# A change to a kernel

A Trainium2 kernel in Tile for eight cores. Each change is traced through the code before it is run; then its result is given, and at the end why.

## The inputs

From the reference program:

~~~python
kernel_name = 'mk_xattn_ffn_d1_seqx_r4_626ebd'
~~~

The reference program's inputs, by name, type and shape, before any split over the cores:

~~~text
x: bfloat16 [2, 512, 512]
ctx_512: bfloat16 [2, 1024, 128]
L0_xattn_Wq: bfloat16 [2048, 512]
L0_xattn_w_kc_q: bfloat16 [16, 128, 384]
L0_xattn_w_kc_kv: bfloat16 [16, 128, 128]
L0_xattn_W_qr: bfloat16 [16, 384, 64]
L0_xattn_W_kr: bfloat16 [16, 128, 64]
L0_xattn_Wo: bfloat16 [512, 2048]
L0_ffn_gate_w: bfloat16 [2048, 512]
L0_ffn_gate_b: bfloat16 [2048]
L0_ffn_val_w: bfloat16 [2048, 512]
L0_ffn_val_b: bfloat16 [2048]
L0_ffn_out_w: bfloat16 [512, 2048]
L0_ffn_out_b: bfloat16 [512]
~~~

## The kernel

This version passes the check below. Parts that the changes do not touch are left out, as marked.

~~~python
import ml_dtypes
import numpy as np
import concourse.bass as bass
import concourse.tile as tile
from concourse import mybir
from concourse.libnrt import PhysicalAddress, logical_to_physical_core_id
from concourse.kernels.custom_comms.operand import get_peer_info
BF = mybir.dt.bfloat16
F8 = mybir.dt.float8e4
F32 = mybir.dt.float32
OP = mybir.AluOpType
AF = mybir.ActivationFunctionType
AX = mybir.AxisListType
ET = mybir.EngineType
HS = ("core_b", "hbm")
ALL = ("core_a", "core_b", "hbm")
ZLO = 1e-20
ZHI = 1e30
GE = (ET.PE, ET.DVE, ET.Activation, ET.Pool, ET.SP)
MAGIC = 12582912.0
GROUP = [list(range(8))]
def input_shard_spec():
# ... lines 23 to 35 left out
def _q_tables():
    inv = (1.0 / 10000.0 ** (np.arange(0, 384, 2, dtype=np.float32) / np.float32(384))).astype(np.float32)
    f = np.arange(512, dtype=np.float32)[:, None] * inv[None, :]
    sin = np.repeat(np.sin(f), 2, axis=-1).T
    cos = np.repeat(np.cos(f), 2, axis=-1).T
    sp = np.concatenate([sin[192:], -sin[:192]], axis=0)
    t = np.stack([cos.reshape(3, 128, 512), sp.reshape(3, 128, 512)])
    return np.ascontiguousarray(t.transpose(2, 1, 0, 3)).astype(ml_dtypes.bfloat16)
def _kv_tables():
    inv = (1.0 / 10000.0 ** (np.arange(0, 128, 2, dtype=np.float32) / np.float32(128))).astype(np.float32)
    f = np.arange(1024, dtype=np.float32)[:, None] * inv[None, :]
    sin = np.repeat(np.sin(f), 2, axis=-1)
    cos = np.repeat(np.cos(f), 2, axis=-1)
    sg = np.concatenate([-sin[:, :64], sin[:, 64:]], axis=1)
    t = np.stack([cos, sg]).reshape(2, 128, 8, 128)
    return np.ascontiguousarray(t.transpose(1, 0, 2, 3)).astype(ml_dtypes.bfloat16)
def _route(arm, r):
    lg = arm.logical - arm.logical % 8 + r
    pa = PhysicalAddress.from_phys(logical_to_physical_core_id(lg, arm.node_id_4), node_id=arm.node_id_4)
    return get_peer_info(arm.pa, pa)
def _some_engines(mask, n, start):
    bits = [i for i in range(16) if mask >> i & 1]
    return sum(1 << bits[(start + k) % len(bits)] for k in range(n))
def kernel(tc: tile.TileContext, ins: dict, outs: list) -> None:
    nc = tc.nc
    V, A, T, G, SP = nc.vector, nc.scalar, nc.tensor, nc.gpsimd, nc.sync
# ... lines 62 to 65 left out
    with (
        tc.tile_pool(name="w", bufs=1) as W,
        tc.tile_pool(name="work", bufs=2) as K,
        tc.tile_pool(name="ptp", bufs=4) as PTP,
        tc.tile_pool(name="ps_s", bufs=3, space=bass.MemoryType.PSUM) as PS,
        tc.tile_pool(name="ps_a", bufs=1, space=bass.MemoryType.PSUM) as PA,
        tc.tile_pool(name="ps_c", bufs=3, space=bass.MemoryType.PSUM) as PC,
        tc.manual_schedule(engines={ET.PE, ET.DVE, ET.Activation, ET.SP, ET.Pool}),
    ):
        xt = W.tile([128, 4, 512], BF, name="xt", tag="e6")
        xr = ins["x"][0, :, :].rearrange("(t p) d -> p t d", p=128)
        ident = W.tile([128, 128], BF, name="ident")
        wq = W.tile([128, 4, 512], BF, name="wq", tag="e7")
        wqs = ins["L0_xattn_Wq"][:, :].rearrange("(h p) d -> p h d", p=128)
        wqr = W.tile([128, 4, 3, 64], BF, name="wqr")
        wkr = W.tile([128, 4, 64], BF, name="wkr")
        wkcq = W.tile([128, 4, 384], BF, name="wkcq", tag="e9")
        wkcqs = ins["L0_xattn_w_kc_q"][:, :, :].rearrange("h k q -> k h q")
        ctx = W.tile([128, 8, 128], BF, name="ctx")
        kvtab = W.tile([128, 2, 8, 128], BF, name="kvtab_s", tag="e8")
        qtab = W.tile([128, 3, 2, 512], BF, name="qtab_s", tag="e1")
        SP.dma_start(out=xt[:, 0, :], in_=xr[:, 0, :])
        A.dma_start(out=xt[:, 1, :], in_=xr[:, 1, :])
        SP.dma_start(out=wq[:, 0, :], in_=wqs[:, 0, :])
        A.dma_start(out=ident[:], in_=ident_d[:])
        SP.dma_start(out=xt[:, 2, :], in_=xr[:, 2, :])
        A.dma_start(out=xt[:, 3, :], in_=xr[:, 3, :])
# ... lines 93 to 101 left out
        wgv = W.tile([128, 2, 2, 512], BF, name="wgv", tag="e2")
        for i, n in enumerate(("L0_ffn_gate_w", "L0_ffn_val_w")):
            SP.dma_start(out=wgv[:, i, :, :], in_=ins[n][:, :].rearrange("(j p) d -> p j d", p=128))
        wout = W.tile([128, 4, 256], BF, name="wout")
        SP.dma_start(out=wout[:], in_=ins["L0_ffn_out_w"][:, :].rearrange("(o p) h -> p o h", p=128))
        wkv = W.tile([128, 4, 128], BF, name="wkv")
        SP.dma_start(out=wkv[:], in_=ins["L0_xattn_w_kc_kv"][:, :, :].rearrange("h k d -> k h d"))
        wo = W.tile([128, 4, 512], BF, name="wo")
# ... lines 110 to 112 left out
        xown = W.tile([128, 512], BF, name="xown")
        SP.dma_start(out=xown[:], in_=ins["x"][0, bass.ds(grp * 128, 128), :])
        gbr = W.tile([2, 2048], BF, name="gbr")
        vb = W.tile([128, 2048], BF, name="vb")
        ob = W.tile([128, 512], BF, name="ob")
# ... lines 118 to 120 left out
        negh = W.tile([128, 4], F32, name="negh")
        V.memset(negh[:], -0.5)
        onesf = W.tile([128, 128], F32, name="onesf")
        V.memset(onesf[:], 1.0)
        c128 = W.tile([128, 1], F32, name="c128")
        V.memset(c128[:], 128.0 / 127.0)
        wz = W.tile([128, 512], BF, name="wz")
        V.memset(wz[:], 0.0)
        kvr = W.tile([128, 8, 136], BF, name="kvr")
        G.memset(kvr[:, :, 128:129], 1.0)
        dum = W.tile([128, 1], F32, name="dum")
        A.activation(out=dum[:], in_=negh[:, 0:1], func=AF.Exp)
        def psc(dt=F32):
            return PC.tile([128, 512] if dt == F32 else [128, 1024], dt, tag="c", name="psc")
        def warm(n, m=512, pool=None):
            if pool is None:
                wp = PA.tile([128, 512], F32, tag="av", name="wp")
            else:
                wp = PS.tile([128, 512], F32, tag="sc", name="wp")
            for _ in range(n):
                T.matmul(wp[:, 0:m], lhsT=wz[:, 0:128], rhs=wz[:, 0:m], start=True, stop=True)
        def a4(ap, a=4):
            return ap.rearrange("p (a b) -> p a b", a=a)
        def ecopy(eng, dst, srct):
            if eng is A:
                A.copy(out=dst, in_=srct)
            else:
                V.tensor_copy(out=dst, in_=srct)
        wqc = W.tile([128, 4, 512], BF, name="wqc", tag="e5")
        wqm = W.tile([128, 4], F32, name="wqm")
        wqT = W.tile([128, 4, 512], BF, name="wqT")
        wqrT = W.tile([128, 2, 448], BF, name="wqrT")
        wkrT = W.tile([128, 2, 128], BF, name="wkrT")
        wfold = W.tile([128, 4, 6, 128], BF, name="wfold")
        woT = W.tile([128, 4, 512], BF, name="woT")
        vo = W.tile([128, 2052], BF, name="vo")
        wom = W.tile([128, 4], F32, name="wom")
        wob = W.tile([128, 4], BF, name="wob")
        starts = [0, 128, 256, 192, 320, 64]
        def wq_tr(h, eng=None):
            pt = psc(BF)
            for d in range(4):
                T.transpose(pt[:, d * 128 : (d + 1) * 128], wqc[:, h, d * 128 : (d + 1) * 128], ident[:])
            if eng is V:
                V.tensor_copy(out=wqT[:, :, h * 128 : (h + 1) * 128], in_=a4(pt[:, 0:512]))
            else:
                A.copy(out=wqT[:, :, h * 128 : (h + 1) * 128], in_=a4(pt[:, 0:512]))
        def rope_tr(p, eng):
            pt = psc(BF)
            for c in range(3):
                for j in range(2):
                    T.transpose(
                        pt[64 * j : 64 * j + 64, c * 128 : (c + 1) * 128], wqr[:, 2 * p + j, c, :], ident[:]
                    )
            T.transpose(
                pt[:, 384:512], wkr[:, 2 * p : 2 * p + 2, :].rearrange("p h r -> p (h r)"), ident[:]
            )
            ecopy(eng, wqrT[:, p, 0:384].rearrange("p (a c) -> p c a", c=3), a4(pt[:, 0:384], 3))
            ecopy(eng, wkrT[:, p, :], pt[:, 384:512])
            V.tensor_copy(out=wqrT[:, p, 384:448], in_=wqrT[:, p, 0:64])
        def fold(h, eng):
            lo = 64 * (h % 2)
            for part in range(2):
                pf = psc()
                for c in range(3):
                    s0 = starts[part * 3 + c]
                    T.matmul(
                        pf[:, c * 128 : (c + 1) * 128],
                        lhsT=wqrT[lo : lo + 64, h // 2, s0 : s0 + 128],
                        rhs=wkrT[lo : lo + 64, h // 2, :], start=True, stop=True,
                    )
                dst = wfold[:, h, part * 3 : part * 3 + 3, :]
                if eng is A:
                    A.copy(out=dst, in_=a4(pf[:, 0:384], 3))
                else:
                    V.tensor_copy(out=dst, in_=a4(pf[:, 0:384], 3))
        def vo_tr(h):
            pt = psc(BF)
            for o in range(4):
                T.transpose(pt[:, o * 128 : (o + 1) * 128], wo[:, o, h * 128 : (h + 1) * 128], ident[:])
            hs = slice(h, h + 1)
            A.activation(out=woT[:, h, :], in_=pt[:, 0:512], func=AF.Identity, accum_out=wom[:, hs])
            V.tensor_scalar(out=wob[:, hs], in0=wom[:, hs], scalar1=1.0 / 512, scalar2=None, op0=OP.mult)
            V.tensor_scalar(out=wom[:, hs], in0=wom[:, hs], scalar1=-1.0 / 512, scalar2=None, op0=OP.mult)
            V.tensor_scalar(out=woT[:, h, :], in0=woT[:, h, :], scalar1=wom[:, hs], scalar2=None, op0=OP.add)
        def vo_mm(h, eng):
            pf = psc()
            T.matmul(pf[:], lhsT=wkv[:, h, :], rhs=woT[:, h, :], start=True, stop=True)
            ecopy(eng, vo[:, h * 512 : (h + 1) * 512], pf[:])
        def vo_mean():
            pf = psc()
            for h in range(4):
                T.matmul(pf[:, h : h + 1], lhsT=wkv[:, h, :], rhs=wob[:, h : h + 1], start=True, stop=True)
            V.tensor_copy(out=vo[:, 2048:2052], in_=pf[:, 0:4])
        mvx = W.tile([128, 2], F32, name="mvx")
        ones2 = W.tile([2, 512], BF, name="ones2")
        nmT = W.tile([2, 128], BF, name="nmT")
        nm2 = W.tile([128, 2], BF, name="nm2")
        def x_stat():
            st = K.tile([128, 6], F32, name="st")
            V.bn_stats(out=st[:], in_=xown[:])
            V.bn_aggr(out=mvx[:], in_=st[:])
            V.tensor_scalar(out=nm2[:, 0:1], in0=mvx[:, 0:1], scalar1=-1.0, scalar2=None, op0=OP.mult)
            V.scalar_tensor_tensor(
                out=nm2[:, 1:2], in0=mvx[:, 0:1], scalar=-1.0, in1=nm2[:, 0:1], op0=OP.mult, op1=OP.subtract
            )
        def fall_zero():
            for f in range(2):
                G.memset(fall[f][:], 0.0)
        def x_row():
            pn = psc(BF)
            T.transpose(pn[0:2, 0:128], nm2[:], ident[:])
            V.tensor_copy(out=nmT[:], in_=pn[0:2, 0:128])
        lnT = W.tile([128, 4, 512], BF, name="lnT", tag="f1")
        qpT = W.tile([128, 4, 512], BF, name="qpT")
        st_q = {}
        def qhk(h):
            pq = psc()
            for d in range(4):
                T.matmul(
                    pq[:], lhsT=wqT[:, d, h * 128 : (h + 1) * 128], rhs=lnT[:, d, :], start=d == 0, stop=d == 3
                )
            qT = K.tile([128, 512], BF, name="qT")
            A.copy(out=qT[:], in_=pq[:])
            st_q["qT"] = qT
            st_q["u"] = K.tile([128, 3, 2, 512], BF, name="u")
        def qbig(h, c):
            pb = psc()
            T.matmul(pb[:], lhsT=wkcq[:, h, c * 128 : (c + 1) * 128], rhs=st_q["qT"][:], start=True, stop=True)
            qb = K.tile([128, 512], BF, name="qb", tag="qT" if c == 2 else "qb")
            A.copy(out=qb[:], in_=pb[:])
            for k in range(2):
                V.tensor_tensor(out=st_q["u"][:, c, k, :], in0=qb[:], in1=qtab[:, c, k, :], op=OP.mult)
        def qrot(h, cs):
            if 0 in cs:
                st_q["pq2"] = psc()
            pq2 = st_q["pq2"]
            for c in cs:
                for k in range(2):
                    T.matmul(
                        pq2[:], lhsT=wfold[:, h, k * 3 + c, :], rhs=st_q["u"][:, c, k, :],
                        start=k + c == 0, stop=k + c == 3,
                    )
            if 2 in cs:
                V.tensor_tensor(out=qpT[:, h, :], in0=pq2[:], in1=rbc[:], op=OP.mult)
        mv = W.tile([128, 4, 2], F32, name="mv")
        ve = W.tile([128, 4], F32, name="ve")
        rstd = W.tile([128, 4], F32, name="rstd")
        rbc = W.tile([128, 512], F32, name="rbc")
        def ln_stats(t):
            st = K.tile([128, 6], F32, name="st")
            V.bn_stats(out=st[:], in_=xt[:, t, :])
            V.bn_aggr(out=mv[:, t, :], in_=st[:])
        def ln_rstd():
            V.tensor_scalar(out=ve[:], in0=mv[:, :, 1], scalar1=1e-5, scalar2=None, op0=OP.add)
            G.tensor_tensor(out=rstd[:], in0=ve[:], in1=negh[:], op=OP.pow)
        rhl = W.tile([128, 2, 4], BF, name="rhl")
        def ln_split():
            V.tensor_copy(out=rhl[:, 0, :], in_=rstd[:])
            V.tensor_tensor(out=rhl[:, 1, :], in0=rstd[:], in1=rhl[:, 0, :], op=OP.subtract)
        def ln_bcast():
            pr = psc()
            for t in range(4):
                for k in range(2):
                    T.matmul(
                        pr[:, t * 128 : (t + 1) * 128], lhsT=rhl[:, k, t : t + 1].broadcast_to([128, 128]),
                        rhs=ident[:], start=k == 0, stop=k == 1,
                    )
            A.copy(out=rbc[:], in_=pr[:])
        def x_tr(t):
            pt = psc(BF)
            for d in range(4):
                T.transpose(pt[:, d * 128 : (d + 1) * 128], xt[:, t, d * 128 : (d + 1) * 128], ident[:])
            A.copy(out=lnT[:, :, t * 128 : (t + 1) * 128], in_=a4(pt[:, 0:512]))
        pq0 = PS.tile([128, 512], F32, tag="sc", name="pq0")
        def qhk0(t):
            for d in range(4):
                T.matmul(
                    pq0[:, t * 128 : (t + 1) * 128], lhsT=wqT[:, d, 0:128], rhs=lnT[:, d, t * 128 : (t + 1) * 128],
                    start=d == 0, stop=d == 3,
                )
        ln_stats(0)
        ln_stats(1)
        stw = K.tile([128, 6], F32, name="st")
        mvw = W.tile([128, 2], F32, name="mvw")
        V.bn_stats(out=stw[:], in_=wq[:, 0, :])
        V.bn_aggr(out=mvw[:], in_=stw[:])
        V.tensor_scalar(out=wqc[:, 0, :], in0=wq[:, 0, :], scalar1=mvw[:, 0:1], scalar2=None, op0=OP.subtract)
# ... lines 309 to 311 left out
        kt = W.tile([128, 8, 128], BF, name="kt")
        kc = W.tile([128, 8, 128], BF, name="kc")
        G.tensor_tensor(out=kt[:, :, 0:64], in0=ctx[:, :, 64:128], in1=kvtab[:, 1, :, 0:64], op=OP.mult)
        fall = [W.tile([128, 8, 256], BF, name="fall%d" % f) for f in range(2)]
        warm(6)
        x_tr(0)
        x_tr(1)
        warm(1)
        x_tr(2)
        wq_tr(0)
        x_tr(3)
        warm(1)
        for t in range(4):
            qhk0(t)
        st_q["qT"] = K.tile([128, 512], BF, name="qT")
        st_q["u"] = K.tile([128, 3, 2, 512], BF, name="u")
        A.copy(out=st_q["qT"][:], in_=pq0[:])
        V.tensor_tensor(out=kt[:, :, 64:128], in0=ctx[:, :, 0:64], in1=kvtab[:, 1, :, 64:128], op=OP.mult)
        V.tensor_tensor(out=kc[:], in0=ctx[:], in1=kvtab[:, 0, :, :], op=OP.mult)
        ln_split()
        rope_tr(0, A)
        warm(1)
        V.tensor_tensor(out=kvr[:, :, 0:128], in0=kc[:], in1=kt[:], op=OP.add)
        kvrT = W.tile([128, 1024], BF, name="kvrT")
# ... lines 336 to 339 left out
        pk = PS.tile([128, 1024], BF, tag="sc", name="pk")
        for b in range(8):
            T.transpose(pk[:, b * 128 : (b + 1) * 128], kvr[:, b, 0:128], ident[:])
        A.copy(out=kvrT[:, 0:512], in_=pk[:, 0:512])
        ln_bcast()
        qrot(0, (0, 1))
        qrot(0, (2,))
        A.copy(out=kvrT[:, 512:1024], in_=pk[:, 512:1024])
        rope_tr(1, A)
        def wq_center(h):
            junk = K.tile([128, 1024], BF, name="junk", tag="ka")
            A.activation(out=junk[:, 0:512], in_=wq[:, h, :], func=AF.Identity, accum_out=wqm[:, h : h + 1])
            eng = V if h == 1 else G
            eng.tensor_scalar(
                out=wqm[:, h : h + 1], in0=wqm[:, h : h + 1], scalar1=1.0 / 512, scalar2=None, op0=OP.mult
            )
            eng.tensor_scalar(
                out=wqc[:, h, :], in0=wq[:, h, :], scalar1=wqm[:, h : h + 1], scalar2=None, op0=OP.subtract
            )
        wq_center(1)
        G.memset(ones2[:], 1.0)
        wsrc = (wgv[:, 0, :, :], wgv[:, 1, :, :], wout[:, :, :])
        asum = W.tile([128, 3], F32, name="asum")
        hp = W.tile([128, 3], F32, name="hp")
        hn = W.tile([128, 3], F32, name="hn")
        gsc = W.tile([128, 3], F32, name="gsc")
        wgvT = W.tile([128, 2, 4, 256], BF, name="wgvT")
        woutT = W.tile([128, 2, 512], BF, name="woutT")
        wgvA = [W.tile([128, 8, 4, 256], BF, name="wgvA%d" % i) for i in range(2)]
        woutA = W.tile([128, 8, 2, 512], BF, name="woutA")
        def gam_sum(i, eng):
            if eng is A:
                junk = K.tile([128, 1024], BF, name="junk", tag="ka")
                A.activation(
                    out=junk[:], in_=wsrc[i].rearrange("p a b -> p (a b)"), func=AF.Abs,
                    accum_out=asum[:, i : i + 1],
                )
                return
            V.tensor_reduce(
                out=asum[:, i : i + 1], in_=wsrc[i].rearrange("p a b -> p (a b)"), axis=AX.X, op=OP.add,
                apply_absolute_value=True,
            )
        gall = W.tile([16, 8, 3], F32, name="gall")
        def gam_send():
            pg = psc()
            T.matmul(pg[0:16, 0:3], lhsT=onesf[:, 0:16], rhs=asum[:], start=True, stop=True)
            gs = W.tile([16, 3], F32, name="gs")
            V.tensor_copy(out=gs[:], in_=pg[0:16, 0:3])
            with tc.collective(replica_groups=GROUP, shared_outs=[gall[:]], sems=1) as cc:
                inc = cc.remote_dma_broadcast_einops(
                    gall[:], gs[:], remote_sem=cc.sems[0], repeat="R p f -> S p R f"
                )
                cc.wait_inc(cc.sems[0], inc, acquire=[gall[:]])
        def gam_get():
            pg2 = psc()
            T.matmul(
                pg2[:, 0:24], lhsT=onesf[0:16, :], rhs=gall[:].rearrange("p a b -> p (a b)"), start=True, stop=True
            )
            gam = W.tile([128, 3], F32, name="gam")
            V.tensor_reduce(out=gam[:], in_=pg2[:, 0:24].rearrange("p (r f) -> p f r", f=3), axis=AX.X, op=OP.add)
            V.tensor_scalar(
                out=gam[:], in0=gam[:], scalar1=1.0 / (16 * 2048 * 512), scalar2=1e-5, op0=OP.mult, op1=OP.max
            )
            V.tensor_scalar(out=hp[:], in0=gam[:], scalar1=0.5, scalar2=None, op0=OP.mult)
            V.tensor_scalar(out=hn[:], in0=gam[:], scalar1=-0.5, scalar2=None, op0=OP.mult)
            V.tensor_scalar(out=gsc[:], in0=gam[:], scalar1=1.0 / 127.0, scalar2=None, op0=OP.mult)
        st_w = {}
        def tern_q(i):
            sf = wsrc[i].rearrange("p a b -> p (a b)")
            lo = K.tile([128, 1024], BF, name="tlo", tag="ka")
            hi = K.tile([128, 1024], BF, name="thi", tag="kc")
            qw = K.tile([128, 1024], BF, name="qw", tag="kb")
            V.tensor_scalar(out=lo[:], in0=sf, scalar1=hn[:, i : i + 1], scalar2=None, op0=OP.is_lt)
            V.tensor_scalar(out=hi[:], in0=sf, scalar1=hp[:, i : i + 1], scalar2=None, op0=OP.is_gt)
            V.tensor_tensor(out=qw[:], in0=hi[:], in1=lo[:], op=OP.subtract)
            st_w[i] = qw
        def tern_t(i, eng):
            qw = st_w[i]
            pt = psc(BF)
            if i < 2:
                for d in range(4):
                    for j in range(2):
                        T.transpose(
                            pt[:, d * 256 + j * 128 : d * 256 + (j + 1) * 128],
                            qw[:, j * 512 + d * 128 : j * 512 + (d + 1) * 128], ident[:],
                        )
                ecopy(eng, wgvT[:, i, :, :].rearrange("p a b -> p (a b)"), pt[:])
            else:
                for j in range(2):
                    for o in range(4):
                        T.transpose(
                            pt[:, j * 512 + o * 128 : j * 512 + (o + 1) * 128],
                            qw[:, o * 256 + j * 128 : o * 256 + (j + 1) * 128], ident[:],
                        )
                st_w["pt2"] = pt
        def tern_e2():
            V.tensor_copy(out=woutT[:].rearrange("p a b -> p (a b)"), in_=st_w["pt2"][:])
        ctxA = W.tile([128, 4, 3, 128], BF, name="ctxA")
        ctxB = W.tile([128, 512], BF, name="ctxB")
        zA = W.tile([128, 3, 4], F32, name="zA")
        st_a = {}
        def S(h, lb):
            sc = PS.tile([128, 512], F32, tag="sc", name="sc")
            T.matmul(sc[:], lhsT=kvrT[:, lb * 128 : (lb + 1) * 128], rhs=qpT[:, h, :], start=True, stop=True)
            pe = PTP.tile([128, 512], BF, name="pe")
            A.activation(out=pe[:], in_=sc[:], func=AF.Exp)
            st_a[lb] = pe
        def AV(h, lb):
            if lb == 0:
                st_a["av"] = PA.tile([128, 4, 256], F32, tag="av", name="av")
            av = st_a["av"]
            for sb in range(4):
                T.matmul(
                    av[:, sb, 0:129], lhsT=st_a[lb][:, sb * 128 : (sb + 1) * 128], rhs=kvr[:, lb, 0:129],
                    start=lb == 0 and sb % 2 == 0, stop=lb == 7 and sb % 2 == 1,
                )
        def norm(h):
            av = st_a["av"]
            rz = K.tile([128, 4], F32, name="rz")
            V.reciprocal(out=rz[:], in_=av[:, :, 128])
            if h == 3:
                guard(av[:, :, 128], 4, "b")
            cn = K.tile([128, 4, 128], BF, name="cn")
            for f in range(2) if h == 3 else [slice(0, 4)]:
                fs = slice(2 * f, 2 * f + 2) if h == 3 else f
                n = 2 if h == 3 else 4
                V.tensor_tensor(
                    out=cn[:, fs, :], in0=av[:, fs, 0:128],
                    in1=rz[:, fs].unsqueeze(2).broadcast_to([128, n, 128]), op=OP.mult,
                )
            if h < 3:
                V.tensor_copy(out=zA[:, h, :], in_=av[:, :, 128])
            st_a["cn"] = cn
        def cn_tr(h):
            pt = psc(BF)
            for sb in range(4):
                T.transpose(pt[:, sb * 128 : (sb + 1) * 128], st_a["cn"][:, sb, :], ident[:])
            V.tensor_copy(out=ctxA[:, :, h, :], in_=a4(pt[:, 0:512]))
        def run(fs):
            for f in fs:
                f[0](*f[1:])
        rcA = W.tile([128, 4, 3, 128], BF, name="rcA")
        rcB = W.tile([128, 4, 128], BF, name="rcB")
# ... lines 483 to 485 left out
        w1v = wgvA[1][:].rearrange("p r b c -> p r (b c)")
        wov = woutA[:].rearrange("p r a b -> p r (a b)")
        def open_group():
            voA.extend(W.tile([128, 2052], BF, name="voA%d" % g, tag=t) for g, t in enumerate(("e6", "e7", "e5", "e8")))
            st_c["cm"] = tc.collective(
                replica_groups=GROUP, shared_outs=[rcA[:], rcB[:], w0v, w1v, wov] + [v[:] for v in voA], sems=10, stream="p"
            )
            st_c["cc"] = st_c["cm"].__enter__()
        def group_send(i, srcf, dstf, local=False):
            cc = st_c["cc"]
            for arm in tc.SwitchCoreId([ET.Pool], n=128):
                r = arm.logical % 8
                base = r - r % 4
                trs = []
                for j in range(4):
                    if local and j == r % 4:
                        continue
                    pi = _route(arm, base + j)
                    n = 5 if local else 4
                    trs.append(
                        bass.RemoteDMATransfer(
                            dma_engine_mask=_some_engines(pi.peer_dma_mask, n, n * ((j - r - 1) % 4)),
                            srcs=[srcf(j)],
                            dsts=[bass.Dst(dstf(r % 4), rid=pi.peer_routing_id, pnc=pi.peer_pid,
                                           write_sem=cc.sems[i].sem)],
                        )
                    )
                cc.remote_dma_fused(trs, local_sem=cc.sems[6 + i])
                if local:
                    G.tensor_copy(out=dstf(r % 4), in_=srcf(r % 4))
        def wcast(i, dst, srct):
            cc = st_c["cc"]
            cc.remote_dma_broadcast_einops(
                dst, srct, remote_sem=cc.sems[3 + i], repeat="R p f -> S p R f",
                local_sem=cc.sems[9] if i == 0 else None,
            )
        def w_send(i):
            wcast(i, (w0v, w1v)[i], wgvT[:, i, :, :].rearrange("p b c -> p (b c)"))
        def vo_send():
            open_group()
            group_send(
                0, lambda j: vo[:], lambda g: voA[g][:], True
            )
        zst = {}
        def guard(z, n, tag):
            c1 = W.tile([128, n], F32, name="zc1" + tag)
            c2 = W.tile([128, n], F32, name="zc2" + tag)
            zcn = W.tile([128, 1], F32, name="zcn" + tag)
            V.tensor_scalar(out=c1[:], in0=z, scalar1=ZLO, scalar2=None, op0=OP.is_ge)
            V.scalar_tensor_tensor(
                out=c2[:], in0=z, scalar=ZHI, in1=c1[:], op0=OP.is_le, op1=OP.mult, accum_out=zcn[:]
            )
            zst[tag] = zcn
        def flag(tag, eng):
            pz = PC.tile([128, 512], F32, tag="c", name="pz")
            T.matmul(pz[0:1, 0:1], lhsT=zst[tag][:], rhs=onesf[:, 0:1], start=True, stop=True)
            zi = W.tile([1, 1], mybir.dt.int32, name="zi" + tag)
            ecopy(eng, zi[:], pz[0:1, 0:1])
            zst[tag] = zi
        def fallback(off, qs, dst, pp):
            def fps(dt=F32):
                return pp[0].tile([128, 512] if dt == F32 else [128, 1024], dt, tag=pp[1], name="fps")
            m2 = K.tile([128, 2], F32, name="m2")
            nm = K.tile([128, 1], F32, name="nm")
            for f in range(2):
                sc = fps()
                T.matmul(sc[:], lhsT=qs, rhs=kvrT[:, 512 * f : 512 * f + 512], start=True, stop=True)
                V.tensor_reduce(out=m2[:, f : f + 1], in_=sc[:], axis=AX.X, op=OP.max)
            V.tensor_reduce(out=nm[:], in_=m2[:], axis=AX.X, op=OP.max)
            V.tensor_scalar(out=nm[:], in0=nm[:], scalar1=-1.0, scalar2=None, op0=OP.mult)
            pf = K.tile([128, 1024], BF, name="pf", tag="u")
            for f in range(2):
                sc = fps()
                T.matmul(sc[:], lhsT=qs, rhs=kvrT[:, 512 * f : 512 * f + 512], start=True, stop=True)
                A.activation(out=pf[:, 512 * f : 512 * f + 512], in_=sc[:], func=AF.Exp, bias=nm[:])
            pT = fps(BF)
            for lb in range(8):
                T.transpose(pT[:, lb * 128 : (lb + 1) * 128], pf[:, lb * 128 : (lb + 1) * 128], ident[:])
            pfT = K.tile([128, 1024], BF, name="pfT", tag="u")
            V.tensor_copy(out=pfT[:], in_=pT[:])
# ... lines 566 to 571 left out
            rzf = K.tile([128, 1], F32, name="rzf")
            V.reciprocal(out=rzf[:], in_=avf[:, 128:129])
            cnf = K.tile([128, 128], BF, name="cnf")
            V.tensor_scalar(out=cnf[:], in0=avf[:, 0:128], scalar1=rzf[:], scalar2=None, op0=OP.mult)
            pc = fps(BF)
            T.transpose(pc[:, 0:128], cnf[:], ident[:])
            V.tensor_copy(out=dst, in_=pc[:, 0:128])
        def redo(tag, full, hs):
            good = nc.values_load(zst[tag][0:1, 0:1], engines=GE, min_val=0, max_val=full)
            with tc.If(good < full):
                with tc.For_i(0, 4, 1) as it:
                    off = it * 128
                    for h in hs:
                        if h == 3:
                            dst = ctxB[:, bass.ds(off, 128)]
                        else:
                            dst = ctxA[:].rearrange("p a b c -> p (a b c)")[:, bass.ds(it * 384 + h * 128, 128)]
                        fallback(off, qpT[:, h, bass.ds(off, 128)], dst, (PS, "sc") if tag == "b" else (PC, "c"))
        def guard_a():
            guard(zA[:].rearrange("p a b -> p (a b)"), 12, "a")
        def send_a():
            redo("a", 1536, (0, 1, 2))
            group_send(
                1, lambda j: ctxA[:, j, :, :].rearrange("p a b -> p (a b)"),
                lambda g: rcA[:, g, :, :].rearrange("p a b -> p (a b)"),
            )
        fills = {
            0: {2: [(wq_tr, 1, V), (wq_center, 2), (gam_sum, 0, V), (gam_sum, 1, V)],
                3: [(fold, 1, V), (gam_sum, 2, A)], 8: [(x_stat,)], 9: [(wq_tr, 2), (gam_send,), (vo_tr, 0), (fall_zero,)]},
            1: {2: [(fold, 2, V), (wq_center, 3)], 3: [(vo_mm, 0, V), (vo_tr, 1)], 4: [(vo_tr, 2)], 5: [(vo_mm, 1, A)],
                6: [(vo_tr, 3)], 7: [(vo_mm, 2, V), (wq_tr, 3)],
                8: [(x_row,), (vo_mm, 3, V), (vo_mean,), (vo_send,)], 9: [(gam_get,)]},
            2: {2: [(fold, 3, V), (tern_q, 0)], 5: [(tern_t, 0, V), (w_send, 0)]},
            3: {2: [(guard_a,)], 3: [(flag, "a", V)], 4: [(send_a,), (tern_q, 1)], 6: [(tern_q, 2)], 8: [(tern_t, 1, A)]},
        }
        for h in range(4):
            def fill(k):
                run(fills[h].get(k, []))
            more = h < 3
            for lb in range(3):
                S(h, lb)
            if 0 < h < 3:
                qhk(h + 1)
            if h == 3:
                cn_tr(2)
            fill(2)
            AV(h, 0)
            S(h, 3)
            if h == 0:
                qhk(1)
            fill(3)
            if 0 < h < 3:
                qbig(h + 1, 0)
            AV(h, 1)
            S(h, 4)
            fill(4)
            if more:
                qbig(h + 1, min(h, 1))
            AV(h, 2)
# ... lines 631 to 633 left out
            fill(5)
            if more:
                qbig(h + 1, 1 + min(h, 1))
            AV(h, 3)
            S(h, 6)
            fill(6)
            if h == 0:
                qbig(1, 2)
            elif more:
                qrot(h + 1, (0,))
            AV(h, 4)
            S(h, 7)
            fill(7)
            if more:
                qrot(h + 1, (0, 1) if h == 0 else (1,))
            AV(h, 5)
            if more:
                qrot(h + 1, (2,))
            fill(8)
            AV(h, 6)
            fill(9)
            AV(h, 7)
            norm(h)
        gbb = W.tile([128, 1024], BF, name="gbb", tag="e9")
        SP.dma_start(out=gbb[:], in_=ins["L0_ffn_gate_b"][0:1024].unsqueeze(0).partition_broadcast(128))
        xs = [psc(), psc()]
        for f in range(2):
            T.matmul(xs[f][:, 0:256], lhsT=ident[:], rhs=xown[:, 256 * f : 256 * f + 256], start=True, stop=False)
            T.matmul(xs[f][:, 0:256], lhsT=nmT[:], rhs=ones2[:, 0:256], start=False, stop=False)
        flag("b", A)
        tern_t(2, V)
        def xs_mm(g, h):
            for f in range(2):
                T.matmul(
                    xs[f][:, 0:256], lhsT=rcA[:, g, h, :] if h < 3 else rcB[:, g, :],
                    rhs=voA[g][:, h * 512 + 256 * f : h * 512 + 256 * f + 256],
                    start=False, stop=g == 3 and h == 3,
                )
        def xm_mm(g, h):
            T.matmul(
                pmn[:, 0:1], lhsT=rcA[:, g, h, :] if h < 3 else rcB[:, g, :],
                rhs=voA[g][:, 2048 + h : 2049 + h], start=g + h == 0, stop=g == 3 and h == 3,
            )
        cc = st_c["cc"]
        cc.wait_inc(cc.sems[0], 15, acquire=[v[:] for v in voA])
        cc.wait_inc(cc.sems[1], 16, acquire=[rcA[:]])
        for f in range(2):
            pt = PS.tile([128, 1024], BF, tag="sc", name="pt3")
            for k in range(2):
                T.transpose(pt[:, k * 128 : (k + 1) * 128], st_a["cn"][:, 2 * f + k, :], ident[:])
            ecopy(A, ctxB[:, 256 * f : 256 * f + 256], pt[:, 0:256])
        redo("b", 512, (3,))
        group_send(2, lambda j: ctxB[:, j * 128 : (j + 1) * 128], lambda g: rcB[:, g, :])
        w_send(1)
        for g in range(4):
            for h in range(3):
                xs_mm(g, h)
        tern_e2()
        wcast(2, wov, woutT[:].rearrange("p a b -> p (a b)"))
        cc.wait_inc(cc.sems[2], 16, acquire=[rcB[:]])
        for g in range(4):
            xs_mm(g, 3)
        A.activation(out=dum[:], in_=negh[:, 0:1], func=AF.Silu)
        ve2 = W.tile([128, 1], F32, name="ve2")
        rs2 = W.tile([128, 1], F32, name="rs2")
        sqj = K.tile([128, 512], BF, name="sqj", tag="qb")
        v2h = W.tile([128, 2], F32, name="v2h")
        mxh = W.tile([128, 2], F32, name="mxh")
        for f in range(2):
            A.activation(
                out=sqj[:, 256 * f : 256 * f + 256], in_=xs[f][:, 0:256], func=AF.Square, scale=512.0**-0.5,
                accum_out=v2h[:, f : f + 1],
            )
            V.tensor_reduce(
                out=mxh[:, 1 - f : 2 - f], in_=xs[1 - f][:, 0:256], axis=AX.X, op=OP.max, apply_absolute_value=True
            )
        mx = W.tile([128, 1], F32, name="mx")
        V.tensor_scalar(
            out=mx[:], in0=mxh[:, 0:1], scalar1=mxh[:, 1:2], scalar2=1e-5 * 1e-5**0.5, op0=OP.max, op1=OP.max
        )
        imx = W.tile([128, 1], F32, name="imx")
        V.reciprocal(out=imx[:], in_=mx[:])
        warm(3)
        pmn = PS.tile([128, 512], F32, tag="sc", name="pmn")
        for g in range(4):
            for h in range(4):
                xm_mm(g, h)
        warm(5)
        xq = W.tile([128, 512], BF, name="xq")
        xq1 = W.tile([128, 512], F32, name="xq1", tag="e4")
        xqT = W.tile([128, 4, 128], BF, name="xqT")
        xb = W.tile([128, 512], F32, name="xb", tag="e8")
        sls = [slice(0, 256), slice(256, 512)]
        A.activation(
            out=xq1[:, sls[1]], in_=xs[1][:, 0:256], func=AF.Relu, scale=imx[:], bias=c128[:]
        )
        V.tensor_scalar(
            out=xq1[:, sls[0]], in0=xs[0][:, 0:256], scalar1=imx[:], scalar2=127.0, op0=OP.mult, op1=OP.mult
        )
        V.tensor_scalar(
            out=xq1[:, sls[0]], in0=xq1[:, sls[0]], scalar1=127.0, scalar2=MAGIC, op0=OP.min, op1=OP.add
        )
        V.tensor_scalar(
            out=xq[:, sls[0]], in0=xq1[:, sls[0]], scalar1=MAGIC - 128.0, scalar2=MAGIC, op0=OP.max, op1=OP.subtract
        )
        V.tensor_scalar(
            out=xq1[:, sls[1]], in0=xq1[:, sls[1]], scalar1=127.0, scalar2=255.0, op0=OP.mult, op1=OP.min
        )
        V.tensor_scalar(
            out=xq[:, sls[1]], in0=xq1[:, sls[1]], scalar1=MAGIC, scalar2=MAGIC + 128.0, op0=OP.add, op1=OP.subtract
        )
        ptx = [PS.tile([128, 1024], BF, tag="sc", name="ptx") for _ in range(2)]
        for f in range(2):
            for d in range(2):
                T.transpose(
                    ptx[f][:, d * 128 : (d + 1) * 128], xq[:, f * 256 + d * 128 : f * 256 + (d + 1) * 128], ident[:]
                )
            ecopy((A, V)[f], xqT[:, 2 * f : 2 * f + 2, :].rearrange("p a b -> p (a b)"), ptx[f][:, 0:256])
            if f == 0:
                warm(1, 256)
        V.scalar_tensor_tensor(
            out=ve2[:], in0=v2h[:, 0:1], scalar=1e-5, in1=v2h[:, 1:2], op0=OP.add, op1=OP.add
        )
        G.tensor_tensor(out=rs2[:], in0=ve2[:], in1=negh[:, 0:1], op=OP.pow)
        gx = W.tile([128, 1], F32, name="gx")
        V.tensor_scalar(out=gx[:], in0=mx[:], scalar1=rs2[:], scalar2=1e-5, op0=OP.mult, op1=OP.max)
        sgv = W.tile([128, 2], F32, name="sgv")
        V.tensor_scalar(out=sgv[:], in0=gsc[:, 0:2], scalar1=gx[:], scalar2=None, op0=OP.mult)
        isg = W.tile([128, 1], F32, name="isg")
        V.reciprocal(out=isg[:], in_=sgv[:, 0:1])
        hl = W.tile([128, 2], BF, name="hl")
        V.tensor_copy(out=hl[:, 0:1], in_=isg[:])
        V.tensor_tensor(out=hl[:, 1:2], in0=isg[:], in1=hl[:, 0:1], op=OP.subtract)
        hlT = W.tile([2, 128], BF, name="hlT")
        hh = W.tile([128, 4, 512], F32, name="hh", tag="e1")
        hm = W.tile([128, 6], F32, name="hm")
        V.memset(hm[:, 5:6], 1e-5)
        hf = hh[:].rearrange("p a b -> p (a b)")
        x3 = W.tile([128, 512], F32, name="x3", tag="e4")
        mt = W.tile([128, 1], F32, name="mt")
        V.tensor_tensor(out=mt[:], in0=pmn[:, 0:1], in1=mvx[:, 0:1], op=OP.add)
        for f in range(2):
            A.activation(out=x3[:, sls[f]], in_=xs[f][:, 0:256], func=AF.Identity, bias=mt[:])
        G.tensor_tensor(out=xb[:], in0=x3[:], in1=ob[:], op=OP.add)
        cc.wait_inc(cc.sems[6], 15, acquire_for_writing=[vo[:]], block_collective=True)
        cc.wait_inc(cc.sems[7], 16, acquire_for_writing=[ctxA[:]], block_collective=True)
        cc.wait_inc(cc.sems[8], 16, acquire_for_writing=[ctxB[:]], block_collective=True)
        cc.wait_inc(
            cc.sems[9], nc.gpsimd.remote_dma_broadcast_local_sem_inc,
            acquire_for_writing=[wgvT[:, 0, :, :].rearrange("p b c -> p (b c)")], block_collective=True,
        )
        cc.wait_inc(cc.sems[3], 16, acquire=[w0v])
        cc.wait_inc(cc.sems[4], 16, acquire=[w1v])
        cc.wait_inc(cc.sems[5], 16, acquire=[wov])
        st_c["cm"].__exit__(None, None, None)
        chunks = ((0, 512), (512, 512), (1024, 512), (1536, 256), (1792, 256))
        def hmax(c):
            c0, w = chunks[c]
            V.tensor_reduce(
                out=hm[:, c : c + 1], in_=hf[:, c0 : c0 + w], axis=AX.X, op=OP.max, apply_absolute_value=True
            )
        def bias_row():
            ph = psc(BF)
            T.transpose(ph[0:2, 0:128], hl[:], ident[:])
            V.tensor_copy(out=hlT[:], in_=ph[0:2, 0:128])
        def wsl(c, i, d):
            c0, w = chunks[c]
            if w == 512:
                return wgvA[i][:, 2 * c : 2 * c + 2, d, :]
            return wgvA[i][:, c0 // 256, d, :]
        gas, vas = {}, {}
        def gate_mm(c, ds=(0, 1, 2, 3)):
            c0, w = chunks[c]
            if 0 in ds:
                gas[c] = PS.tile([128, 512], F32, tag="sc", name="ga")
            for d in ds:
                T.matmul(
                    gas[c][:, 0:w], lhsT=xqT[:, d, :], rhs=wsl(c, 0, d), start=d == 0, stop=d == 3 and c < 2
                )
            if c >= 2:
                T.matmul(gas[c][:, 0:w], lhsT=hlT[:], rhs=gbr[:, c0 : c0 + w], start=False, stop=True)
        def val_mm(c):
            c0, w = chunks[c]
            vas[c] = psc()
            for d in range(4):
                T.matmul(vas[c][:, 0:w], lhsT=xqT[:, d, :], rhs=wsl(c, 1, d), start=d == 0, stop=d == 3)
        g2s, v1s = {}, {}
        def gate_ev(c):
            c0, w = chunks[c]
            cs = slice(c0, c0 + w)
            g2s[c] = K.tile([128, 512], F32, name="g2", tag="kb")
            if c < 2:
                g1 = K.tile([128, 512], F32, name="g1", tag="ka")
                V.scalar_tensor_tensor(
                    out=g1[:], in0=gas[c][:], scalar=sgv[:, 0:1], in1=gbb[:, cs], op0=OP.mult, op1=OP.add
                )
                A.activation(out=g2s[c][:], in_=g1[:], func=AF.Silu)
            else:
                A.activation(out=g2s[c][:, 0:w], in_=gas[c][:, 0:w], func=AF.Silu, scale=sgv[:, 0:1])
        def val_ev(c):
            c0, w = chunks[c]
            cs = slice(c0, c0 + w)
            v1s[c] = K.tile([128, 512], F32, name="v1", tag="kc")
            if c == 1:
                A.activation(out=v1s[c][:], in_=vas[c][:], func=AF.Identity, scale=sgv[:, 1:2])
                G.tensor_tensor(out=v1s[c][:], in0=v1s[c][:], in1=vb[:, cs], op=OP.add)
            else:
                V.scalar_tensor_tensor(
                    out=v1s[c][:, 0:w], in0=vas[c][:, 0:w], scalar=sgv[:, 1:2], in1=vb[:, cs], op0=OP.mult, op1=OP.add
                )
        def hprod(c):
            c0, w = chunks[c]
            V.tensor_tensor(out=hf[:, c0 : c0 + w], in0=g2s[c][:, 0:w], in1=v1s[c][:, 0:w], op=OP.mult)
# ... lines 847 to 877 left out
        mh = W.tile([128, 1], F32, name="mh")
        V.tensor_reduce(out=mh[:], in_=hm[:], axis=AX.X, op=OP.max)
        imh = W.tile([128, 1], F32, name="imh")
        V.reciprocal(out=imh[:], in_=mh[:])
        warm(17)
        hqT = W.tile([128, 16, 128], BF, name="hqT", tag="f1")
        po = [PA.tile([128, 512], F32, tag="av", name="po2a"), PS.tile([128, 512], F32, tag="sc", name="po2b")]
        q1 = [K.tile([128, 512], F32, name="q1", tag=("ka", "kb", "kb", "kc")[c]) for c in range(4)]
        hq = [K.tile([128, 512], BF, name="hq", tag=("qT", "qT", "qb", "qb")[c]) for c in range(4)]
        pts = {}
        def q_r(c):
            A.activation(out=q1[c][:], in_=hh[:, c, :], func=AF.Relu, scale=imh[:], bias=c128[:])
# ... lines 890 to 903 left out
        def q_v1(c):
            V.tensor_scalar(out=q1[c][:], in0=q1[c][:], scalar1=127.0, scalar2=255.0, op0=OP.mult, op1=OP.min)
        def q_v2(c):
            V.tensor_scalar(
                out=hq[c][:], in0=q1[c][:], scalar1=MAGIC, scalar2=MAGIC + 128.0, op0=OP.add, op1=OP.subtract
            )
        def q_t0(f):
            pts[0] = psc(BF)
            for j in range(2):
                T.transpose(
                    pts[0][:, j * 128 : (j + 1) * 128], hq[0][:, 256 * f + j * 128 : 256 * f + (j + 1) * 128], ident[:]
                )
            ecopy((V, A)[f], hqT[:, 2 * f : 2 * f + 2, :].rearrange("p a b -> p (a b)"), pts[0][:, 0:256])
        def q_t(c):
            pts[c] = psc(BF)
            for j in range(4):
                T.transpose(pts[c][:, j * 128 : (j + 1) * 128], hq[c][:, j * 128 : (j + 1) * 128], ident[:])
        def q_e(c, eng):
            dst = hqT[:, 4 * c : 4 * c + 4, :].rearrange("p a b -> p (a b)")
            if eng is A:
                A.copy(out=dst, in_=pts[c][:, 0:512])
            else:
                V.tensor_copy(out=dst, in_=pts[c][:, 0:512])
        def q_mm(ks, f):
            for k in ks:
                T.matmul(
                    po[f][:, 0:256], lhsT=hqT[:, k, :], rhs=woutA[:, k // 2, k % 2, 256 * f : 256 * f + 256],
                    start=k == 0, stop=k == 15,
                )
# ... lines 933 to 960 left out
        so = W.tile([128, 1], F32, name="so")
        V.tensor_scalar(out=so[:], in0=mh[:], scalar1=gsc[:, 2:3], scalar2=None, op0=OP.mult)
        fin = W.tile([128, 2, 256], BF, name="fin")
# ... lines 964 to 984 left out
        for f in range(2):
            (SP if f == 0 else A).dma_start(out=oview[:, :, 256 * f : 256 * f + 256], in_=fall[f][:])
~~~

## The check

Each version is built for the chip and then run in the instruction-level simulator with its race detector on. The run must end, and the outputs must be finite and agree with the reference within bounds. A version can fail by a data race, a semaphore race, a deadlock, NaN or inf, wrong values, a read of memory that it has not written, or a refusal by the build. The simulator fills memory that was never written with NaN and refuses most reads of bytes that still belong to an earlier tile. Tile gives a tile its slot at its first write; tiles of one tag take their slots in the order in which the code first writes them, while other ready work may be reordered; a deadlock over slots is found when the kernel is built. The race detector takes semaphore waits and drains, with what follows from them, as order. Queue order serves between TensorE's matmuls and transposes, except in the row-tile case below; on another engine it does not order a compute instruction's write after an earlier compute instruction's read, whatever the distance. It also counts as data races, when nothing orders them, two engines on one PSUM bank and 32-partition quadrant, reads included; two matmuls from different row tiles of one tiling mode into one bank and quadrant; and two Pool instructions in which different Q7 cores both read or both write the same 16 partitions, the cores being counted from each operand's start partition. A wait on an engine's compute instruction covers its earlier compute instructions. Most reads of SBUF or PSUM bytes last written under another tensor's name are refused, padding included.

## Change 1, to the kernel above

~~~diff
--- before.py
+++ after.py
@@ -415,7 +415,7 @@
             st_w[i] = qw
         def tern_t(i, eng):
             qw = st_w[i]
-            pt = psc(BF)
+            pt = psc(BF) if i < 2 else PA.tile([128, 1024], BF, tag="av", name="pt2")
             if i < 2:
                 for d in range(4):
                     for j in range(2):
@@ -432,8 +432,8 @@
                             qw[:, o * 256 + j * 128 : o * 256 + (j + 1) * 128], ident[:],
                         )
                 st_w["pt2"] = pt
-        def tern_e2():
-            V.tensor_copy(out=woutT[:].rearrange("p a b -> p (a b)"), in_=st_w["pt2"][:])
+        def tern_e2(j):
+            A.copy(out=woutT[:, j, :], in_=st_w["pt2"][:, 512 * j : 512 * j + 512])
         ctxA = W.tile([128, 4, 3, 128], BF, name="ctxA")
         ctxB = W.tile([128, 512], BF, name="ctxB")
         zA = W.tile([128, 3, 4], F32, name="zA")
@@ -537,7 +537,7 @@
             )
             zst[tag] = zcn
         def flag(tag, eng):
-            pz = PC.tile([128, 512], F32, tag="c", name="pz")
+            pz = PS.tile([128, 512], F32, tag="sc", name="pz") if tag == "b" else psc()
             T.matmul(pz[0:1, 0:1], lhsT=zst[tag][:], rhs=onesf[:, 0:1], start=True, stop=True)
             zi = W.tile([1, 1], mybir.dt.int32, name="zi" + tag)
             ecopy(eng, zi[:], pz[0:1, 0:1])
@@ -595,6 +595,12 @@
                 1, lambda j: ctxA[:, j, :, :].rearrange("p a b -> p (a b)"),
                 lambda g: rcA[:, g, :, :].rearrange("p a b -> p (a b)"),
             )
+        xs = []
+        def xs_init():
+            xs.extend((psc(), psc()))
+            for f in range(2):
+                T.matmul(xs[f][:, 0:256], lhsT=ident[:], rhs=xown[:, 256 * f : 256 * f + 256], start=True, stop=False)
+                T.matmul(xs[f][:, 0:256], lhsT=nmT[:], rhs=ones2[:, 0:256], start=False, stop=False)
         fills = {
             0: {2: [(wq_tr, 1, V), (wq_center, 2), (gam_sum, 0, V), (gam_sum, 1, V)],
                 3: [(fold, 1, V), (gam_sum, 2, A)], 8: [(x_stat,)], 9: [(wq_tr, 2), (gam_send,), (vo_tr, 0), (fall_zero,)]},
@@ -602,7 +608,7 @@
                 6: [(vo_tr, 3)], 7: [(vo_mm, 2, V), (wq_tr, 3)],
                 8: [(x_row,), (vo_mm, 3, V), (vo_mean,), (vo_send,)], 9: [(gam_get,)]},
             2: {2: [(fold, 3, V), (tern_q, 0)], 5: [(tern_t, 0, V), (w_send, 0)]},
-            3: {2: [(guard_a,)], 3: [(flag, "a", V)], 4: [(send_a,), (tern_q, 1)], 6: [(tern_q, 2)], 8: [(tern_t, 1, A)]},
+            3: {2: [(guard_a,)], 3: [(flag, "a", V)], 4: [(send_a,), (xs_init,), (tern_q, 1)], 6: [(tern_q, 2)], 8: [(tern_t, 1, A)]},
         }
         for h in range(4):
             def fill(k):
@@ -656,12 +662,6 @@
             norm(h)
         gbb = W.tile([128, 1024], BF, name="gbb", tag="e9")
         SP.dma_start(out=gbb[:], in_=ins["L0_ffn_gate_b"][0:1024].unsqueeze(0).partition_broadcast(128))
-        xs = [psc(), psc()]
-        for f in range(2):
-            T.matmul(xs[f][:, 0:256], lhsT=ident[:], rhs=xown[:, 256 * f : 256 * f + 256], start=True, stop=False)
-            T.matmul(xs[f][:, 0:256], lhsT=nmT[:], rhs=ones2[:, 0:256], start=False, stop=False)
-        flag("b", A)
-        tern_t(2, V)
         def xs_mm(g, h):
             for f in range(2):
                 T.matmul(
@@ -677,19 +677,25 @@
         cc = st_c["cc"]
         cc.wait_inc(cc.sems[0], 15, acquire=[v[:] for v in voA])
         cc.wait_inc(cc.sems[1], 16, acquire=[rcA[:]])
-        for f in range(2):
+        order = [(g, h) for g in range(4) for h in range(3)]
+        def xs_next(n):
+            for _ in range(n):
+                xs_mm(*order.pop(0))
+        def ctx_tr(f):
             pt = PS.tile([128, 1024], BF, tag="sc", name="pt3")
             for k in range(2):
                 T.transpose(pt[:, k * 128 : (k + 1) * 128], st_a["cn"][:, 2 * f + k, :], ident[:])
             ecopy(A, ctxB[:, 256 * f : 256 * f + 256], pt[:, 0:256])
+        xs_next(2)
+        flag("b", A)
+        xs_next(1)
+        ctx_tr(0)
+        xs_next(1)
+        ctx_tr(1)
         redo("b", 512, (3,))
         group_send(2, lambda j: ctxB[:, j * 128 : (j + 1) * 128], lambda g: rcB[:, g, :])
         w_send(1)
-        for g in range(4):
-            for h in range(3):
-                xs_mm(g, h)
-        tern_e2()
-        wcast(2, wov, woutT[:].rearrange("p a b -> p (a b)"))
+        xs_next(8)
         cc.wait_inc(cc.sems[2], 16, acquire=[rcB[:]])
         for g in range(4):
             xs_mm(g, 3)
@@ -713,12 +719,12 @@
         )
         imx = W.tile([128, 1], F32, name="imx")
         V.reciprocal(out=imx[:], in_=mx[:])
-        warm(3)
+        tern_t(2, None)
         pmn = PS.tile([128, 512], F32, tag="sc", name="pmn")
         for g in range(4):
             for h in range(4):
                 xm_mm(g, h)
-        warm(5)
+        warm(5, pool=PS)
         xq = W.tile([128, 512], BF, name="xq")
         xq1 = W.tile([128, 512], F32, name="xq1", tag="e4")
         xqT = W.tile([128, 4, 128], BF, name="xqT")
@@ -750,11 +756,13 @@
                 )
             ecopy((A, V)[f], xqT[:, 2 * f : 2 * f + 2, :].rearrange("p a b -> p (a b)"), ptx[f][:, 0:256])
             if f == 0:
-                warm(1, 256)
+                tern_e2(0)
         V.scalar_tensor_tensor(
             out=ve2[:], in0=v2h[:, 0:1], scalar=1e-5, in1=v2h[:, 1:2], op0=OP.add, op1=OP.add
         )
         G.tensor_tensor(out=rs2[:], in0=ve2[:], in1=negh[:, 0:1], op=OP.pow)
+        tern_e2(1)
+        wcast(2, wov, woutT[:].rearrange("p a b -> p (a b)"))
         gx = W.tile([128, 1], F32, name="gx")
         V.tensor_scalar(out=gx[:], in0=mx[:], scalar1=rs2[:], scalar2=1e-5, op0=OP.mult, op1=OP.max)
         sgv = W.tile([128, 2], F32, name="sgv")
~~~

### Trace

1. The hunks, in order.
 - `tern_t`: for i = 2 the tile is `pt2` in pool PA, tag "av"; for i < 2 it stays in PC.
 - `tern_e2(j)`: one ScalarE copy per half of `woutT`, instead of one VectorE copy.
 - `flag`: "b" takes a PS tile, tag "sc"; "a" takes `psc()`.
 - `xs_init`: the two `xs` tiles and their four opening matmuls, as a function.
 - `fills[3][4]`: `xs_init` runs between `send_a` and `tern_q(1)`.
 - After the loop: the `xs` opening, `flag("b", A)` and `tern_t(2, V)` are removed.
 - `ctx_tr`, `xs_next`: the `xs` matmuls are interleaved with the flag and the transposes; `wcast(2)` leaves this place.
 - `warm(3)` becomes `tern_t(2, None)`; `warm(5)` goes to PS; `warm(1, 256)` becomes `tern_e2(0)`; `tern_e2(1)` and `wcast(2)` follow the `rs2` instruction.

2. PSUM space. PS has 3 slots of one bank. PA has one slot sized by `av`, 4·256·4 = 4096 bytes, so two banks. PC has 3. That is 8 banks before and after. `pt2` is 1024·2 = 2048 bytes, one bank, and fits the PA slot.

3. `pt2` lifetime in PA. Does anything else take tag "av" between its first write and last read? Its predecessor is `av` of h = 3, whose readers are the VectorE instructions of `norm(3)`, including `guard(av[:, :, 128], 4, "b")`. All precede `tern_t(2, None)` in the code and wait on nothing behind it. The old `warm(3)`, `warm(5)` and `warm(1, 256)` would each have asked for the single PA slot; two are gone and the third has `pool=PS`. The next printed users, `warm(17)` and `po2a`, come after `tern_e2(1)`, and ScalarE reaches that copy without needing them. The slot passes in order.

4. Contents of `pt2`. Transposes write columns j·512 + o·128: 0, 128, 256, 384, then 512 to 896 with width 128, so all 1024 are written. `tern_e2(0)` reads 0:512 and `tern_e2(1)` reads 512:1024, into `woutT[:, 0, :]` and `woutT[:, 1, :]`. That is the old flat copy cut in two. ScalarE may read PSUM at any dtype at element alignment, as the Trainium skill's PSUM page states, and the outputs are in SBUF. All eight transposes precede the first copy, and no PE write enters this bank between the copies, so no bank collision arises.

5. Source of the late transposes. `qw` for i = 2 has tag "kb" with two buffers. Could a later "kb" tile need that slot before `tern_t(2, None)`? The order is qw0, qw1, qw2, then `g2`, whose uses in `gate_ev` lie beyond the moved call. `sqj` has tag "qb" and the printed `fallback` uses "u". Nothing collides.

6. PC slots with `xs` held earlier. In h = 3 the requests are `cn_tr(2)`, `flag("a")`, the `redo("a")` tiles, xs0, xs1, and `tern_t(1)` at fill 8. `send_a` runs `redo` before `xs_init`, so the fallback still has all three slots. After `xs_init` two are held and `tern_t(1)` uses the third. `pz` and `pt2` no longer ask for PC. The next printed `psc` requests are called from the left-out lines 847 to 877, after the `x3` activations that read `xs` last. Lines 631 to 633 are left out and are not guessed at.

7. Operands of `xs_init`. `xown` comes from a DMA at the start; `nmT` is written in `x_row` at h = 1 fill 8; `ones2` is memset before the loop. All have writers ahead. `xs.extend` mutates the enclosing list, so `xs_mm` and the later readers see two tiles. The first matmul has `start=True` and each tile has its own bank, so the intervening AV groups in PA cannot clear its bits.

8. Accumulation count. `order` holds 4·3 = 12 pairs. Pops: 2 + 1 + 1 + 8 = 12. The first is (0,0), a middle one (1,0), the last (3,2). Then `xs_mm(g, 3)` runs four times and (3,3) carries stop. Each pair is added once. The group stays open across `redo("b")`, whose matmuls go to PS banks.

9. Early reads of `rcA` and `voA`. `cc.wait_inc(cc.sems[0], 15, ...)` and `cc.wait_inc(cc.sems[1], 16, acquire=[rcA[:]])` stand before `xs_next(2)`. Does `flag("b")`, now behind these reads on PE, close a cycle between cores? Peers issue `group_send(1)` in h = 3 fill 4, before their own wait on sems[1], and that send does not depend on flag b. Pool on this core has finished the wait before it needs `zib`. Nothing circular follows.

10. PS slots. The order is sc of lb 5, 6, 7, then `pz`, `pt3`, `pt3`, the conditional fallback, `pmn`, `wp`, `ptx0`, `ptx1`. Here `pmn` lives until `mt`, which on VectorE comes after the copy of `ptx1`. If slots rotated strictly, `ptx1` would take the slot of `pmn`: PE would wait on `mt`, and `mt` would stand behind the copy of `ptx1`, a deadlock. Are slots strictly rotated? The passing code held xs0 and xs1 in PC and then wrote `pz` and `pt2`; strict rotation would have put `pt2` on xs0, whose remaining matmuls come later on PE, and the build would have stopped. So slots come from those that are free. `wp` has only PE writers, which precede `ptx1`, so its slot is available. `ptx0` uses the third.

11. `pz` in PS. The matmul writes `pz[0:1, 0:1]` and `ecopy(eng, zi[:], pz[0:1, 0:1])` reads just that. `zst["b"]` was set in `norm(3)`. ScalarE then does the two `ctxB` copies; `redo("b")` waits for `zib` as before.

12. The moved `wcast(2)`. Pool order is now `group_send(2)`, `w_send(1)`, wait on sems[2], `rs2`, `wcast(2)`, `xb`, waits 6 to 9, then 3, 4, 5. Every core issues its group 2 send before waiting on sems[2], and `wcast(2)` before waiting on sems[5]. Sems[5] has only this broadcast as source, so the total of 16 is unchanged. Both halves of `woutT` are copied before the send in code, so it depends on both. `woutT` is not written afterwards, and `woutA` is read only in `q_mm`, after the acquire of `wov`. The removed place had no wait of its own.

13. ScalarE and PE neighbours. `tern_e2(0)` follows the `ptx0` copy and needs only `pt2`, written on PE before `pmn`. The `warm(5, pool=PS)` tile is opened by its own `start=True` and never read. `ptx` columns 0:256 are written by two transposes per f before the copies.

14. Weighing. No step leaves a fault. The riskiest new access is `ptx1` in PS with `pmn` and `wp` in front; free-slot allocation, shown by the old `pz` and `pt2` order in PC, closes it. Next is `pt2` in the single PA slot, closed by `warm(5, pool=PS)`. The forecast is a pass, with some doubt left for the unprinted lines.

Verdict before the run: it passes the check (chance of passing: 86 in 100).

### Result

The version passed the check.

## Why change 1 passed

A near version deadlocked:

~~~text
concourse.bass_interp.DeadlockException: Deadlock detected!
Tile fps_1208 (needed by I-1193, BassTileConditionalBlock from kernel.py::581) is waiting for a slot of tag 'c' of pool 'ps_c' (bufs=3); only 2 of that tag's slots are held (by psc_1161, psc_1162), but this control-flow block can't start until as many are free as its body uses.
If the tiles on a line above must be live at the same time, raise bufs= for their tag or give some of them another tag.
Core 0, ins I-1338, BassTileSwitchBlock from kernel.py::496 deadlocked waiting for instruction I-1249, InstTensorCopy from kernel.py::578 to complete in instruction I-1338
[cut]
~~~

From that version to this one:

~~~diff
--- before.py
+++ after.py
@@ -609,5 +609,5 @@
                 8: [(x_row,), (vo_mm, 3, V), (vo_mean,), (vo_send,)], 9: [(gam_get,)]},
             2: {2: [(fold, 3, V), (tern_q, 0)], 5: [(tern_t, 0, V), (w_send, 0)]},
-            3: {2: [(guard_a,)], 3: [(xs_init,), (flag, "a", V)], 4: [(send_a,), (tern_q, 1)], 6: [(tern_q, 2)], 8: [(tern_t, 1, A)]},
+            3: {2: [(guard_a,)], 3: [(flag, "a", V)], 4: [(send_a,), (xs_init,), (tern_q, 1)], 6: [(tern_q, 2)], 8: [(tern_t, 1, A)]},
         }
         for h in range(4):
~~~

The change holds two PC slots for `xs` from head 3 onward. The place it could most easily have broken is `redo("a")`, whose `fallback` body takes its tiles from `(PC, "c")`, a tag with `bufs=3`.

The message states the deciding rule: "this control-flow block can't start until as many are free as its body uses". The body needs more slots than the one left.

In the near version `(xs_init,)` stands at fill 3, before `(send_a,)`. `psc_1161` and `psc_1162` hold two of the three slots; they are the two `xs` tiles, since moving `(xs_init,)` alone removes the deadlock. They are released only after the `x3` activations, which need `rcA`, filled by `group_send(1)`; that send follows the conditional block. The wait therefore closes on itself, and the build finds it.

Here the entry is `4: [(send_a,), (xs_init,), (tern_q, 1)]`. `send_a` runs `redo("a", 1536, (0, 1, 2))` first, so all three slots can come free for the block, and `xs` takes its two afterwards. `tern_t(1, A)` then uses the third.

The second conditional, `redo("b")`, runs while `xs` is held, but its `pp` is `(PS, "sc")`. Both `flag("b")` and `pt2` also left PC.

On a chip. No chip run of this version is shown, and a pass in the simulator leaves that open.

The trace in hindsight. Step 6 decided it: "`send_a` runs `redo` before `xs_init`, so the fallback still has all three slots". That is the line the near version reversed.

Step 9 is false: "Pool on this core has finished the wait before it needs `zib`". `cc.wait_inc` without `block_collective` executes nothing; the readers of `rcA` and `voA` wait. Step 12's "wait on sems[2]" in Pool order is false likewise; PE's reads of `rcB` wait. So is its "then 3, 4, 5": those three calls also lack `block_collective=True`, so the reads of `w0v`, `w1v` and `wov` wait, while waits 6 to 9 do run on Pool. Both conclusions survive.

Step 10 reached free-slot allocation by inference from the passing code; the pass settles that `ptx1` finds a slot. Steps 6, 3 and 10 leaned on unprinted lines of `fallback` and of the final stage for tile users.

To carry over. When PSUM tiles are opened earlier and held long, check every conditional block that comes after them in the same tag for the slots that its own new tiles need: as the message here puts it, the block "can't start until as many are free as its body uses".
